# A change to a kernel

A Trainium2 kernel in raw Bass. Each change is traced through the code before it is run; then its result is given, and at the end why.

## The inputs

The reference program's inputs, by name, type and shape:

~~~text
L0_attn_x: float32 [32, 256, 128]
L0_attn_Wq: float32 [128, 128]
L0_attn_bq: float32 [128]
L0_attn_Wk: float32 [128, 128]
L0_attn_bk: float32 [128]
L0_attn_Wv: float32 [128, 128]
L0_attn_bv: float32 [128]
L0_attn_Wo: float32 [128, 128]
L0_attn_bo: float32 [128]
L0_attn_prior_lambda: float32 []
L0_ffn_gate_w: float32 [12, 128]
L0_ffn_expert_bias: float32 [12]
L0_ffn_w1: float32 [8, 256, 128]
L0_ffn_w2: float32 [8, 128, 256]
~~~

## The kernel

This version passes the check below. Parts that the changes do not touch are left out, as marked.

~~~python
from contextlib import ExitStack
import concourse.bass as bass
from concourse import mybir
F32 = mybir.dt.float32
F32R = mybir.dt.float32r
BF16 = mybir.dt.bfloat16
I32 = mybir.dt.int32
ALU = mybir.AluOpType
ACT = mybir.ActivationFunctionType
AX = mybir.AxisListType
P = 128
def wait(eng, sem, value):
    if not (isinstance(value, int) and value <= 0):
        eng.wait_ge(sem, value)
def alone(eng, waits_met):
    eng.sem_inc(waits_met, 1)
def bc(ap, axis, n):
    ap = ap.unsqueeze(axis)
    shape = list(ap.shape)
    shape[axis] = n
    return ap.broadcast_to(shape)
def build(nc, x, wq, bq, wk, bk, wv, bv, wo, bo, lam, gate, ebias, w1, w2, ident, tri, prior, out, reach):
    N, D = x.shape
    E = gate.shape[1]
    FE = w1.shape[1] // 256
    L = prior.shape[0]
    H, HD = 16, 8
    TILES = N // P
    NBATCH = N // L
    G, J = 4, 4
    KT = L // P
    QSCALE = float(HD) ** -0.5
    EPS = 1e-5
    LOWEST = -3.0e38
    SEG = ((0, 8), (8, 8), (16, 16), (32, 16), (48, 16), (0, 16), (16, 16), (32, 16), (48, 8), (56, 8))
    NSEG = len(SEG)
    HALF = 5
    TS = max(n for _, n in SEG)
    GS = 256
    groups = [(2 * n * P + FE * (GS - 1)) // GS for _, n in SEG]
    NG = max(groups)
    SLOTS = NG * GS
    FAR = float(8 * SLOTS)
    MAGIC = float(2 ** 23)
    WE = 1024
    RX, RY = 6, 4
    def through(counts):
        total = [0]
        for c in counts:
            total.append(total[-1] + c)
        return total
# ... lines 52 to 54 left out
    PHASES = {2: (2, 4), 10: (3, 5), 18: (4, 6), 20: (5, None), 26: (6, 7), 30: (7, 8), NBATCH: (8, None)}
    ADDS = {-1: (0, 2, 8), 0: (1, 0, 4), 1: (1, 4, 8), 3: (2, 0, 4), 4: (2, 4, 8), 5: (2, 8, 12), 6: (2, 12, 16),
# ... lines 57 to 59 left out
    def landed(q):
        return sum(32 * SEG[i][1] for i in range(q % 2, q + 1, 2))
    assert D == P and FE * 256 == w1.shape[1] and KT == 2 and G * J == H and E == 12 and FE == 8
    sizes = sorted(set(groups))
    xg_all = {(n, i): nc.dram_tensor(f"xg{n}_{i}", (n * GS, 2 * D), BF16).ap() for n in sizes for i in range(2)}
    yg_all = {(n, i): nc.dram_tensor(f"yg{n}_{i}", (n * GS + 16, D), F32).ap() for n in sizes for i in range(2)}
    xg = [xg_all[n, q % 2] for q, n in enumerate(groups)]
    yg = [yg_all[n, q % 2] for q, n in enumerate(groups)]
    with ExitStack() as ctx:
        def sb(name, shape, dt=F32):
            return ctx.enter_context(nc.sbuf_tensor(name, shape, dt))
        def sem(name):
            return ctx.enter_context(nc.semaphore(name))
# ... lines 73 to 76 left out
        y_back = big[:].rearrange("p (t c d) -> p t c d", c=2, d=D)
        probs = sb("probs", [P, 2, J, 2 * L])
        w_all = sb("w_all", [P, FE * WE], BF16)
        gate_t = sb("gate_t", [P, E])
# ... lines 81 to 153 left out
        lam_b = sb("lam_b", [P, 1])
        prior_f = sb("prior_f", [P, KT, L])
        prior_hi = sb("prior_hi", [P, KT, L], F32R)
        prior_lo = sb("prior_lo", [P, KT, L], F32R)
# ... lines 158 to 163 left out
        a_xt_lo = sb("a_xt_lo", [P, L], BF16)
        q_op = sb("q_op", [P, 2, G, L], BF16)
        k_op = sb("k_op", [P, 2, G, L], BF16)
        q_sel = sb("q_sel", [P, 2, 2 * L], BF16)
# ... lines 168 to 176 left out
        o_lo = sb("o_lo", [P, L], BF16)
        o_b = sb("o_b", [P, KT, D])
        banks = ctx.enter_context(nc.psum_tensor("banks", [P, 8, 512], F32))
        x_in = [sem(f"x_in{s}") for s in range(HALF)]
        consts_in, w1_in, w2_in, gate_in, attn_in = (
            sem("consts_in"), sem("w1_in"), sem("w2_in"), sem("gate_in"), sem("attn_in"))
        zero_in = {k: sem(f"zero_in{k[0]}_{k[1]}") for k in xg_all}
        out_stored = sem("out_stored")
        pool_set, dve_set, pool_split, ffn_ready, tri_ready, attn_ready, attn_pool_ready, bias_turned, bias_ready = (
            sem("pool_set"), sem("dve_set"), sem("pool_split"), sem("ffn_ready"), sem("tri_ready"), sem("attn_ready"),
            sem("attn_pool_ready"), sem("bias_turned"), sem("bias_ready"))
        waits_met = sem("waits_met")
        R = {n: sem(f"r_{n}") for n in (
            "stats_done aggr_done eps_added rstd_done xn_ready xn_turned xtf_ready gate_done hi_done split_done "
            "step gap_ready tanh_ready weights_ready chosen_ready ranked_done ranks_read "
            "owners_ready slots_ready zero_added").split()}
        C = {n: sem(f"c_{n}") for n in (
            "up_done hi_ready lo_ready down_done y_ready").split()}
        scattered = [sem(f"scattered{i}") for i in range(2)]
        cols_in = [sem(f"cols_in{i}") for i in range(RX)]
        y_out = [sem(f"y_out{i}") for i in range(RY)]
        gathered = [sem(f"gathered{t}") for t in range(TS)]
        combined = sem("combined")
        A = {n: sem(f"a_{n}") for n in (
            "stats_done var_ready rstd_ready rstd_step norm_step xn_ready xn_turned xt_hi_ready xt_ready "
            "k_done k_sel_ready k_ready q_done q_sel_ready q_ready v_done v_ready "
            "raw_done max_done max_step cols_ready cols_turned shift_ready "
            "st_done exp_done pv_done ot_ready ot_turned rden_step o_ready "
            "on_turned o_hi_ready o_ready2 proj_done biased x_added").split()}
        def tile_cols(t, n=1):
            return x_all[:, bass.ds(t * D, n * D)]
        block = ctx.enter_context(nc.Block())
        @block.sync
        def _(sp):
            x_tiles = x.rearrange("(n p) d -> p n d", p=P)
            xv = x_all[:].rearrange("p (n d) -> p n d", d=D)
            def load_x(q):
                t0, nt = SEG[q]
                sp.dma_start(xv[:, t0:t0 + nt, :], x_tiles[:, t0:t0 + nt, :]).then_inc(x_in[q], 16)
            load_x(0)
            sp.dma_start(ident_f[:], ident).then_inc(consts_in, 16)
            sp.dma_start(tri_f[:], tri).then_inc(consts_in, 16)
            sp.dma_start(gate_t[:], gate).then_inc(gate_in, 16)
            sp.dma_start(ebias_b[:], ebias.broadcast_to([P, E])).then_inc(gate_in, 16)
            def clear(n, i):
                sp.dma_start(xg_all[n, i].rearrange("(n p) c -> p n c", p=P),
                             bc(zeros[:], 1, 2 * n)).then_inc(zero_in[n, i], 16)
                sp.dma_start(yg_all[n, i][n * GS:n * GS + 16, :], zeros[0:16, :].bitcast(F32)).then_inc(zero_in[n, i], 16)
            load_x(1)
            sp.wait_ge(pool_set, 1)
            clear(sizes[0], 0)
            sp.dma_start(big[:, 0:FE * 256], w1).then_inc(w1_in, 16)
            sp.dma_start(big[:, FE * 256:], w2).then_inc(w2_in, 16)
            clear(sizes[0], 1)
            for n, w in enumerate((wq, wk, wv, wo)):
# ... lines 232 to 236 left out
            sp.dma_start(lam_b[:], lam.broadcast_to([P, 1])).then_inc(attn_in, 16)
            sp.dma_start(prior_f[:], prior.rearrange("(t p) c -> p t c", p=P)).then_inc(attn_in, 16)
            load_x(2)
            clear(sizes[1], 0)
# ... lines 241 to 243 left out
            def load_cols(q, g):
                n = G0[q] + g
                if g == 0:
                    sp.wait_ge(scattered[q % 2], landed(q))
                wait(sp, C["up_done"], n + 1 - RX)
                sp.dma_start_transpose(x_cols[:, n % RX], xg[q][g * GS:(g + 1) * GS, :]).then_inc(cols_in[n % RX], 16)
            def store_y(q, g):
                n = G0[q] + g
                if g == 0 and q >= 2:
                    sp.wait_ge(combined, T0[q - 1])
                wait(sp, C["y_ready"], n + 1)
                rows = yg[q][g * GS:(g + 1) * GS, :]
                sp.dma_start(rows.rearrange("(j p) d -> p j d", p=P), y_rows[:, n % RY]).then_inc(y_out[n % RY], 16)
            def store_out(q):
                t0, nt = SEG[q]
                sp.wait_ge(combined, T0[q + 1])
                sp.dma_start(out_tiles[:, t0:t0 + nt, :], xv[:, t0:t0 + nt, :]).then_inc(out_stored, 16)
            out_tiles = out.rearrange("(n p) d -> p n d", p=P)
            AHEAD = RX + 3
# ... lines 263 to 275 left out
        U, Y, GR, TF = (0, 1), (2, 3), 4, 7
        ST, MX, PV, M = (0, 1), (2, 3), (4, 5), (6, 7)
        RK = 256
        @block.tensor
        def _(pe):
            def turn_tokens(q, k):
                m = K0[q] + k
                wait(pe, R["xn_ready"], m + 1)
                wait(pe, R["xtf_ready"], m)
                for t in range(4):
                    mm = pe.transpose(banks[:, TF, bass.ts(t, P)], xn[:, 4 * k + t, :], ident_f[:])
                mm.then_inc(R["xn_turned"], 1)
            def gate_logits(q, k):
                m = K0[q] + k
                wait(pe, R["xtf_ready"], m + 1)
                if k == 0:
                    wait(pe, R["ranks_read"], q)
                for t in range(4):
                    mm = pe.matmul(banks[:, GR, bass.ts(4 * k + t, E)], xt_f[:, k % 2, bass.ts(t, P)], gate_t[:],
                                   start=True, stop=True)
                mm.then_inc(R["gate_done"], 1)
            def count_ranks(q):
                nt = SEG[q][1]
                wait(pe, R["chosen_ready"], q + 1)
                if q == 0:
                    pe.wait_ge(tri_ready, 1)
                pe.matmul(banks[:, GR, RK:RK + nt * E], tri_h[:], chosen[:, 0:nt * E], start=True, stop=False,
                          skip_group_check=True)
                for k in range(1, nt + 1):
                    mm = pe.matmul(banks[:, GR, RK + k * E:RK + (nt + 1) * E], ones_h[:],
                                   chosen[:, 0:(nt + 1 - k) * E], start=False, stop=k == nt, skip_group_check=True)
                mm.then_inc(R["ranked_done"], 1)
            def route(q):
                nk = SEG[q][1] // 4
                for k in range(nk):
                    turn_tokens(q, k)
                    if k >= 1:
                        gate_logits(q, k - 1)
                gate_logits(q, nk - 1)
                count_ranks(q)
            def load_owner(q, g):
                return pe.value_load(owner[0:1, q % 4, g:g + 1], min_val=0, max_val=(FE - 1) * WE)
            def up(q, g, e):
                n = G0[q] + g
                pe.wait_ge(cols_in[n % RX], 16 * (n // RX + 1))
                wait(pe, C["hi_ready"], n - 1)
                hi, lo = x_cols[:, n % RX, 0, :], x_cols[:, n % RX, 1, :]
                for c in range(2):
                    o = banks[:, U[n % 2], bass.ts(c, GS)]
                    w_hi = w_all[:, bass.ds(e + c * P, P)]
                    w_lo = w_all[:, bass.ds(e + 256 + c * P, P)]
                    pe.matmul(o, w_hi, hi, start=True, stop=False)
                    pe.matmul(o, w_hi, lo, start=False, stop=False)
                    mm = pe.matmul(o, w_lo, hi, start=False, stop=True)
                mm.then_inc(C["up_done"], 1)
            def down(q, g, e):
                n = G0[q] + g
                wait(pe, C["lo_ready"], n + 1)
                wait(pe, C["y_ready"], n - 1)
                for c in range(2):
                    w_hi = w_all[:, bass.ds(e + 512 + c * P, P)]
                    w_lo = w_all[:, bass.ds(e + 768 + c * P, P)]
                    for j in range(2):
                        o = banks[:, Y[n % 2], bass.ts(j, P)]
                        cols = bass.ds(c * GS + j * P, P)
                        pe.matmul(o, h_hi[:, n % 4, cols], w_hi, start=c == 0 and j == 0, stop=False,
                                  skip_group_check=True)
                        pe.matmul(o, h_hi[:, n % 4, cols], w_lo, start=False, stop=False, skip_group_check=True)
                        mm = pe.matmul(o, h_lo[:, n % 4, cols], w_hi, start=False, stop=c == 1, skip_group_check=True)
                mm.then_inc(C["down_done"], 1)
            def experts(q, nxt=None):
                held = {}
                ng = groups[q]
                nk = SEG[nxt][1] // 4 if nxt else 0
                pe.wait_ge(R["owners_ready"], q + 1)
                for g in range(ng + 2):
                    if g < ng:
                        held[g] = load_owner(q, g)
                        up(q, g, held[g])
                    if g >= 2:
                        down(q, g - 2, held.pop(g - 2))
                    if 6 <= g < 6 + nk:
                        turn_tokens(nxt, g - 6)
                    if 7 <= g < 7 + nk:
                        gate_logits(nxt, g - 7)
                    if nk and g == 14:
                        count_ranks(nxt)
            def banks_left(b):
                pe.wait_ge(A["exp_done"], 16 * b)
                pe.wait_ge(A["max_done"], 16 * b + 10 if b < NBATCH else 16 * b)
                pe.wait_ge(A["ot_ready"], 2 * b - 1)
                wait(pe, A["shift_ready"], 2 * b + 1 if b < NBATCH else 2 * b)
                wait(pe, A["biased"], b - 1)
            def banks_back(q, nxt=None):
                pe.wait_ge(C["hi_ready"], G0[q + 1])
                pe.wait_ge(C["y_ready"], G0[q + 1])
                if nxt:
                    pe.wait_ge(R["xtf_ready"], K0[nxt + 1])
                    pe.wait_ge(R["ranks_read"], nxt + 1)
# ... lines 375 to 384 left out
            for which in range(2):
                for g in range(G):
                    mm = pe.matmul(banks[:, M[1], G * which + g:G * which + g + 1],
                                   bias_f[:, which, J * g:J * g + J, :].rearrange("p j c -> p (j c)"),
                                   ident_f[0:1, 0:1], start=True, stop=True)
            mm.then_inc(bias_turned, 1)
            pe.wait_ge(bias_ready, 1)
            def project(o, w_hi, w_lo, g2, done):
                for k in range(2):
                    g = 2 * g2 + k
                    cols = o[:, bass.ts(k, L)]
                    wh = w_hi[:, J * g:J * g + J, :].rearrange("p j c -> p (j c)")
                    wl = w_lo[:, J * g:J * g + J, :].rearrange("p j c -> p (j c)")
                    pe.matmul(cols, wh, a_xt_hi[:], start=True, stop=False)
                    pe.matmul(cols, wh, a_xt_lo[:], start=False, stop=False)
                    mm = pe.matmul(cols, wl, a_xt_hi[:], start=False, stop=True)
                mm.then_inc(done, 1)
            def raw_half(par, v, k):
                gp, qt, j = v // 8, v % 8 // 4, v % 4
                r, g = 32 * j, 2 * gp + k
                return pe.matmul(banks[:, MX[v % 2], bass.ts(k, L)],
                                 q_op[r:r + 32, par, g, bass.ts(qt, P)], k_op[r:r + 32, par, g, :],
                                 start=True, stop=True)
            def score_half(par, u, k):
                gp, kt, j = u // 8, u % 8 // 4, u % 4
                r, g = 32 * j, 2 * gp + k
                return pe.matmul(banks[:, ST[u % 2], bass.ts(k, L)], k_op[r:r + 32, par, g, bass.ts(kt, P)],
                                 q_op[r:r + 32, par, g, :], start=k == 0, stop=True, skip_group_check=True)
            def four_scores(b, par, u, rb, rpar, v):
                if rb is not None:
                    wait(pe, A["q_ready"], 2 * rb + v // 8 + 1)
                    wait(pe, A["k_ready"], 2 * rb + v // 8 + 1)
                if b is not None:
                    wait(pe, A["shift_ready"], 2 * b + u // 8 + 1)
                for k in range(2):
                    for i in range(2):
                        if b is not None:
                            if k == 0:
                                wait(pe, A["exp_done"], 16 * b + u + i - 1)
                            score_half(par, u + i, k)
                        if rb is not None:
                            if k == 0:
                                wait(pe, A["max_done"], 16 * rb + v + i - 1)
                            mm = raw_half(rpar, v + i, k)
                            if k == 1:
                                mm.then_inc(A["raw_done"], 1)
            def add_prior(u):
                kt = u % 8 // 4
                o = banks[:, ST[u % 2], :].rearrange("p (k c) -> p k c", k=2)
                c0, c1 = max(0, kt * P - reach), min(L, kt * P + P + reach)
                pe.matmul(o[:, :, c0:c1], ident_r[:], bc(prior_hi[:, kt, c0:c1], 1, 2),
                          start=False, stop=True, skip_group_check=True)
                mm = pe.matmul(o[:, :, c0:c1], ident_r[:], bc(prior_lo[:, kt, c0:c1], 1, 2),
                               start=False, stop=True, skip_group_check=True)
                mm.then_inc(A["st_done"], 1)
            def weighted(b, par, w):
                gp, kt, k = w // 4, w % 4 // 2, w % 2
                wait(pe, A["exp_done"], 16 * b + 4 * (w // 2) + 4)
                if w == 0:
                    wait(pe, A["v_ready"], b + 1)
                    wait(pe, A["ot_ready"], 2 * b - 1)
                if w == 4:
                    wait(pe, A["ot_ready"], 2 * b)
                for j in range(J):
                    mm = pe.matmul(banks[32 * j:32 * j + 32, PV[gp], bass.ts(k, L)],
                                   v_op[:, par, kt, J * (2 * gp + k) + j, :],
                                   probs[:, w // 2 % 2, j, bass.ts(k, L)],
                                   start=kt == 0 and k == 0, stop=kt == 1, skip_group_check=True)
                mm.then_inc(A["pv_done"], 1)
            def turn_cols(b, par, gp):
                wait(pe, A["cols_ready"], 2 * b + gp + 1)
                o = banks[:, M[1], :].bitcast(BF16)
                for k in range(2):
                    for qt in range(KT):
                        mm = pe.transpose(o[:, bass.ts(2 * k + qt, P)],
                                          max_cols[:, gp, k, qt].rearrange("p j c -> p (j c)"), ident_h[:])
                mm.then_inc(A["cols_turned"], 1)
            def turn(b, par, ahead=True, main=True, behind=True):
                nxt = 1 - par
                for s in range(8):
                    rb, rpar, v = (b, par, 2 * s + 10) if s < 3 else (b + 1, nxt, 2 * s - 6)
                    raws = main if s < 3 else ahead
                    four_scores(b if main else None, par, 2 * s, rb if raws else None, rpar, v)
                    if main:
                        add_prior(2 * s)
                        add_prior(2 * s + 1)
                    if s == 0:
                        if behind:
                            weighted(b - 1, nxt, 6)
                        if ahead:
                            wait(pe, A["xn_ready"], b + 2)
                            wait(pe, A["biased"], b - 1)
                            for t in range(KT):
                                mm = pe.transpose(banks[:, M[0], bass.ts(t, P)], a_xn[:, t, :], ident_f[:])
                            mm.then_inc(A["xn_turned"], 1)
                    if s == 1:
                        if behind:
                            weighted(b - 1, nxt, 7)
                        if ahead:
                            wait(pe, A["shift_ready"], 2 * b + 1)
                            wait(pe, A["xt_ready"], b + 2)
                            project(banks[:, M[1], :], wk_hi, wk_lo, 0, A["k_done"])
                            project(banks[:, M[0], :], wq_hi, wq_lo, 0, A["q_done"])
                    if s == 2:
                        if main:
                            weighted(b, par, 0)
                        if ahead:
                            wait(pe, A["k_ready"], 2 * b + 3)
                            project(banks[:, M[1], :], wk_hi, wk_lo, 1, A["k_done"])
                            wait(pe, A["q_ready"], 2 * b + 3)
                            project(banks[:, M[0], :], wq_hi, wq_lo, 1, A["q_done"])
                    if s == 3:
                        if main:
                            weighted(b, par, 1)
                            if ahead:
                                wait(pe, A["k_ready"], 2 * b + 4)
                            turn_cols(b, par, 1)
                        if ahead:
                            wait(pe, A["q_ready"], 2 * b + 4)
                            for t in range(KT):
                                o = banks[:, M[0], bass.ts(t, P)]
                                pe.matmul(o, a_xt_hi[:, bass.ts(t, P)], wv_hi[:], start=True, stop=False)
                                pe.matmul(o, a_xt_hi[:, bass.ts(t, P)], wv_lo[:], start=False, stop=False)
                                mm = pe.matmul(o, a_xt_lo[:, bass.ts(t, P)], wv_hi[:], start=False, stop=True)
                            mm.then_inc(A["v_done"], 1)
                    if s == 4:
                        if main:
                            weighted(b, par, 2)
                        if behind:
                            wait(pe, A["ot_ready"], 2 * b)
                            wait(pe, A["o_ready2"], b - 1)
                            wait(pe, A["shift_ready"], 2 * b + 2 if main else 2 * b)
                            for qt in range(KT):
                                if qt == 1:
                                    wait(pe, A["v_ready"], b + 2 if ahead else NBATCH)
                                    wait(pe, A["biased"], b - 1)
                                for g in range(G):
                                    mm = pe.transpose(banks[:, M[1 - qt], bass.ts(g, P)],
                                                      ot_sb[:, g, bass.ts(qt, P)], ident_f[:])
                                mm.then_inc(A["ot_turned"], 1)
                    if s == 5:
                        if main:
                            weighted(b, par, 3)
                        if behind:
                            wait(pe, A["o_ready"], 2 * b)
                            for t in range(KT):
                                mm = pe.transpose(banks[:, M[1], bass.ts(t, P)], o_n[:, t, :], ident_f[:])
                            mm.then_inc(A["on_turned"], 1)
                    if s == 6:
                        if main:
                            weighted(b, par, 4)
                        if behind:
                            wait(pe, A["o_ready2"], b)
                            for t in range(KT):
                                o = banks[:, M[0], bass.ts(t, P)]
                                pe.matmul(o, o_hi[:, bass.ts(t, P)], wo_hi[:], start=True, stop=False)
                                pe.matmul(o, o_hi[:, bass.ts(t, P)], wo_lo[:], start=False, stop=False)
                                mm = pe.matmul(o, o_lo[:, bass.ts(t, P)], wo_hi[:], start=False, stop=True)
                            mm.then_inc(A["proj_done"], 1)
                    if s == 7:
                        if ahead:
# ... lines 546 to 548 left out
                            turn_cols(b + 1, nxt, 0)
                        if main:
                            weighted(b, par, 5)
            turn(-1, 1, main=False, behind=False)
            turn(0, 0, behind=False)
            for b in range(1, NBATCH - 1):
# ... lines 555 to 564 left out
            banks_back(q, nxt)
            turn(NBATCH, 0, ahead=False, main=False)
            route(9)
            experts(9)
        @block.scalar
        def _(act):
            def token_cols(q, k):
                m = K0[q] + k
                wait(act, R["xn_turned"], m + 1)
                wait(act, R["gate_done"], m - 1)
                act.activation(xt_f[:, k % 2, :], banks[:, TF, :], ACT.Copy).then_inc(R["xtf_ready"], 1)
            def weigh(q):
                wait(act, R["gap_ready"], q + 1)
                wait(act, R["weights_ready"], q)
                nt = SEG[q][1]
                act.activation(tanh_gap[:, 0:nt], gap[:, 0:nt], ACT.Tanh, scale=0.5).then_inc(R["tanh_ready"], 1)
            def route(q):
                for k in range(SEG[q][1] // 4):
                    token_cols(q, k)
                weigh(q)
            def silu(q, g):
                n = G0[q] + g
                wait(act, C["up_done"], n + 1)
                wait(act, C["lo_ready"], n - 2)
                act.activation(h_f[:, n % 3, :], banks[:, U[n % 2], :], ACT.Silu)
                wait(act, C["down_done"], n - 3)
                act.activation(h_hi[:, n % 4, :], banks[:, U[n % 2], :], ACT.Silu).then_inc(C["hi_ready"], 1)
            def take_y(q, g):
                n = G0[q] + g
                wait(act, C["down_done"], n + 1)
                wait(act, y_out[n % RY], 16 * (n // RY))
                act.activation(y_rows[:, n % RY].rearrange("p j d -> p (j d)"), banks[:, Y[n % 2], 0:GS],
                               ACT.Copy).then_inc(C["y_ready"], 1)
            def experts(q, nxt=None):
                ng = groups[q]
                nk = SEG[nxt][1] // 4 if nxt else 0
                for g in range(ng + 2):
                    if g < ng:
                        silu(q, g)
                    if g >= 2:
                        take_y(q, g - 2)
                    if 6 <= g < 6 + nk:
                        token_cols(nxt, g - 6)
                    if nk and g == 13:
                        weigh(nxt)
            route(0)
            route(1)
            experts(0, 2)
            experts(1, 3)
            act.wait_ge(attn_ready, 1)
            act.wait_ge(bias_ready, 1)
            def low_rows(sel, which, g2):
                for k in range(2):
                    g = 2 * g2 + k
                    i = act.activation(sel[:, g2, bass.ts(k, L)], banks[:, M[which], bass.ts(k, L)], ACT.Identity,
                                       bias=bias_sel[:, which, g:g + 1], scale=neg_lo[:, which:which + 1])
                return i
            def turn(b, par, ahead=True, main=True, behind=True):
                for s in range(8):
                    for u in (2 * s, 2 * s + 1):
                        if main:
                            q = u // 4
                            wait(act, A["st_done"], 16 * b + u + 1)
                            wait(act, A["pv_done"], 8 * b + 2 * q - 2)
                            act.activation(probs[:, q % 2, u % 4, :], banks[:, ST[u % 2], :],
                                           ACT.Exp).then_inc(A["exp_done"], 1)
                    if s == 0 and ahead:
                        wait(act, A["xn_turned"], b + 2)
                        wait(act, A["v_done"], b + 1)
                        act.activation(a_xt_hi[:], banks[:, M[0], 0:L], ACT.Copy).then_inc(A["xt_hi_ready"], 1)
                    if s in (1, 2) and ahead:
                        n = 2 * (b + 1) + s - 1
                        wait(act, A["k_done"], n + 1)
                        wait(act, A["k_ready"], n - 1)
                        low_rows(k_sel, 1, s - 1).then_inc(A["k_sel_ready"], 1)
                        wait(act, A["q_done"], n + 1)
                        wait(act, A["q_ready"], n - 1)
                        low_rows(q_sel, 0, s - 1).then_inc(A["q_sel_ready"], 1)
                    if s == 3 and behind:
                        wait(act, A["pv_done"], 8 * b)
                        wait(act, A["ot_turned"], 2 * b - 2)
                        act.activation(ot_sb[:, 2:4, :].rearrange("p g c -> p (g c)"),
                                       banks[:, PV[1], :], ACT.Copy).then_inc(A["ot_ready"], 1)
                    if s == 5 and behind:
                        wait(act, A["on_turned"], b)
                        wait(act, A["proj_done"], b - 1)
                        act.activation(o_hi[:], banks[:, M[1], 0:L], ACT.Copy).then_inc(A["o_hi_ready"], 1)
                    if s == 6 and main:
                        wait(act, A["pv_done"], 8 * b + 4)
                        wait(act, A["ot_turned"], 2 * b)
                        act.activation(ot_sb[:, 0:2, :].rearrange("p g c -> p (g c)"),
                                       banks[:, PV[0], :], ACT.Copy).then_inc(A["ot_ready"], 1)
            turn(-1, 1, main=False, behind=False)
            turn(0, 0, behind=False)
            for b in range(1, NBATCH - 1):
# ... lines 660 to 663 left out
            experts(*PHASES[NBATCH])
            turn(NBATCH, 0, ahead=False, main=False)
            route(9)
            experts(9)
        @block.gpsimd
        def _(pool):
# ... lines 670 to 675 left out
            pool.iota(first_slot[:], pattern=[[GS, NG]], base=0, channel_multiplier=0,
                      allow_small_or_imprecise_dtypes=True)
            pool.iota(rank[:], pattern=[[-1, E]], base=E, channel_multiplier=0,
                      allow_small_or_imprecise_dtypes=True).then_inc(pool_set, 1)
            pool.memset(neg_half[:], -0.5)
            pool.memset(bias_f[:], 0.0).then_inc(pool_set, 1)
            pool.wait_ge(pool_set, 2)
            pool.memset(bias_f[:, 1, :, 3 * HD:3 * HD + 2], 1.0).then_inc(pool_set, 1)
            def token_root(q):
                pool.wait_ge(R["aggr_done"], q + 1)
                nt = SEG[q][1]
                pool.tensor_scalar(var_eps[:, 0:nt], meanvar[:, 0:nt, 1], EPS, 1.0, ALU.add,
                                   ALU.mult).then_inc(R["eps_added"], 1)
                pool.wait_ge(R["eps_added"], q + 1)
                pool.tensor_tensor(rstd[:, 0:nt], var_eps[:, 0:nt], neg_half[:, 0:nt],
                                   ALU.pow).then_inc(R["rstd_done"], 1)
# ... lines 692 to 704 left out
            def gather_rows(q, t0, t1):
                if t0 == 0:
                    for r in range(RY):
                        pool.wait_ge(y_out[r], 16 * ((G0[q + 1] - r + RY - 1) // RY))
                wait(pool, combined, T0[q] + t1 - TS)
                for t in range(t0, t1):
                    for c in range(2):
                        i = (T0[q] + t) % TS
                        pool.indirect_dma_start(
                            y_back[:, i, c, :], None, yg[q],
                            bass.IndirectOffsetOnAxis(slots[:, q % 4, c, t:t + 1], 0)).then_inc(gathered[i], 16)
            def attention_constants():
                n = [0]
                def done(ins):
                    n[0] += 1
                    ins.then_inc(pool_split, 1)
                    pool.wait_ge(pool_split, n[0])
                def split(hi, lo, src):
                    done(pool.tensor_copy(hi, src))
                    return pool.tensor_tensor(lo, src, hi, ALU.subtract)
                pool.memset(max_cols[:], 0.0)
                pool.memset(v_op[:], 0.0)
# ... lines 727 to 732 left out
                pool.wait_ge(dve_set, 3)
                for src, hi, lo in ((wq_s[:], wq_hi, wq_lo), (wstage[:, 1, :], wk_hi, wk_lo)):
                    s3 = src.rearrange("p (h d) -> p h d", d=HD)
                    for r in range(3):
                        split(hi[:, :, HD * r:HD * r + HD], lo[:, :, HD * r:HD * r + HD], s3)
                split(wv_hi[:], wv_lo[:], wstage[:, 2, :])
                split(wo_hi[:], wo_lo[:], wstage[:, 3, :]).then_inc(attn_pool_ready, 1)
            def root(S, b, n, ve, rs, mv):
                wait(pool, S["var_ready"], b + 1)
                alone(pool, waits_met)
                pool.tensor_scalar(ve[:], mv[:, :, 1], EPS, 1.0, ALU.add, ALU.mult).then_inc(S["rstd_step"], 1)
                wait(pool, S["rstd_step"], b + 1)
                wait(pool, S["xn_ready"], b)
                pool.tensor_tensor(rs[:], ve[:], neg_half[:, 0:n], ALU.pow).then_inc(S["rstd_ready"], 1)
            def norm_apply(S, b, tile0, n, mv, rs, dst):
                wait(pool, S["var_ready"], b + 1)
                wait(pool, S["xn_turned"], b)
                pool.tensor_tensor(dst[:], tile_cols(tile0, n).rearrange("p (t d) -> p t d", d=D),
                                   bc(mv[:, :, 0], 2, D), ALU.subtract).then_inc(S["norm_step"], 1)
                wait(pool, S["norm_step"], b + 1)
                wait(pool, S["rstd_ready"], b + 1)
                pool.tensor_tensor(dst[:], dst[:], bc(rs[:], 2, D), ALU.mult).then_inc(S["xn_ready"], 1)
            def batch_norm(b):
                root(A, b, KT, a_var_eps, a_rstd, a_meanvar)
                norm_apply(A, b, KT * b, KT, a_meanvar, a_rstd, a_xn)
            def scatter_turns(q, b, nb=4):
                for i in range(SEG[q][1] // nb):
                    scatter_rows(q, nb * i, nb * i + nb)
                    if i % 2 == 0:
                        batch_norm(b + 2 + i // 2)
            def gather_turns(q, b, nb=4):
                for i in range(SEG[q][1] // nb):
                    gather_rows(q, nb * i, nb * i + nb)
                    if i % 2 == 0:
                        batch_norm(b + 2 + i // 2)
            def norm_turns(b0, b1):
                for b in range(b0, b1):
                    batch_norm(b + 2)
# ... lines 771 to 810 left out
        def _(dve):
# ... lines 812 to 825 left out
            def link(ins):
                steps[0] += 1
                ins.then_inc(R["step"], 1)
                dve.wait_ge(R["step"], steps[0])
            def token_stats(q, k):
                t0 = SEG[q][0]
                if k == 0 and q < HALF:
                    dve.wait_ge(x_in[q], 16)
                if k == 0 and q >= HALF:
                    dve.wait_ge(A["x_added"], (t0 + SEG[q][1]) // KT)
                for t in range(4 * k, 4 * k + 4):
                    i = dve.bn_stats(stats[:, t, :], tile_cols(t0 + t))
                i.then_inc(R["stats_done"], 1)
            def token_moments(q):
                dve.wait_ge(R["stats_done"], K0[q + 1])
                wait(dve, R["xn_ready"], K0[q])
                for t in range(SEG[q][1]):
                    i = dve.bn_aggr(meanvar[:, t, :], stats[:, t, :])
                i.then_inc(R["aggr_done"], 1)
# ... lines 845 to 860 left out
            def first_choice(q):
                nt = SEG[q][1]
                dve.wait_ge(R["gate_done"], K0[q + 1])
                link(dve.tensor_tensor(logits[:, 0:nt], banks[:, GR, 0:nt * E].rearrange("p (t e) -> p t e", e=E),
                                       bc(ebias_b[:], 1, nt), ALU.add))
                link(dve.tensor_reduce(top0[:, 0:nt], logits[:, 0:nt], AX.X, ALU.max))
                link(dve.tensor_tensor(eq[:, 0:nt], logits[:, 0:nt], bc(top0[:, 0:nt], 2, E), ALU.is_equal))
                link(dve.tensor_tensor(ranked[:, 0:nt], eq[:, 0:nt], bc(rank[:], 1, nt), ALU.mult))
                link(dve.tensor_reduce(first0[:, 0:nt], ranked[:, 0:nt], AX.X, ALU.max))
                link(dve.tensor_tensor(hot0[:, 0:nt], bc(rank[:], 1, nt), bc(first0[:, 0:nt], 2, E), ALU.is_equal))
            def second_choice(q):
                nt = SEG[q][1]
# ... lines 873 to 875 left out
                dve.tensor_tensor(gap[:, 0:nt], top0[:, 0:nt], top1[:, 0:nt], ALU.subtract).then_inc(R["gap_ready"], 1)
                link(dve.tensor_tensor(eq[:, 0:nt], masked[:, 0:nt], bc(top1[:, 0:nt], 2, E), ALU.is_equal))
                link(dve.tensor_tensor(ranked[:, 0:nt], eq[:, 0:nt], bc(rank[:], 1, nt), ALU.mult))
                link(dve.tensor_reduce(first1[:, 0:nt], ranked[:, 0:nt], AX.X, ALU.max))
                link(dve.tensor_tensor(hot1[:, 0:nt], bc(rank[:], 1, nt), bc(first1[:, 0:nt], 2, E), ALU.is_equal))
                wait(dve, R["ranked_done"], q)
                dve.tensor_tensor(chosen[:, 0:nt * E].rearrange("p (t e) -> p t e", e=E), hot0[:, 0:nt], hot1[:, 0:nt],
                                  ALU.add).then_inc(R["chosen_ready"], 1)
            def weights(q):
                nt = SEG[q][1]
                dve.wait_ge(R["tanh_ready"], q + 1)
                dve.tensor_scalar(wts[:, q % 4, 0, 0:nt], tanh_gap[:, 0:nt], 0.25, 0.25, ALU.mult, ALU.add)
                dve.tensor_scalar(wts[:, q % 4, 1, 0:nt], tanh_gap[:, 0:nt], -0.25, 0.25, ALU.mult,
                                  ALU.add).then_inc(R["weights_ready"], 1)
                dve.wait_ge(R["weights_ready"], q + 1)
                dve.scalar_tensor_tensor(z0[:, 0:nt], first0[:, 0:nt], float(E - FE), wts[:, q % 4, 0, 0:nt], ALU.is_le, ALU.mult)
                link(dve.scalar_tensor_tensor(z1[:, 0:nt], first1[:, 0:nt], float(E - FE), wts[:, q % 4, 1, 0:nt],
                                              ALU.is_le, ALU.mult))
                link(dve.tensor_tensor(w_zero[:, 0:nt], z0[:, 0:nt], z1[:, 0:nt], ALU.add))
            def expert_bases(q):
# ... lines 896 to 904 left out
                link(dve.tensor_tensor(ends[:], scan2[:, 4:], scan2[:, 0:FE], ALU.add))
                dve.tensor_tensor(past[:], bc(first_slot[0:1, :], 2, FE), bc(ends[0:1, :], 1, NG), ALU.is_ge)
                link(dve.tensor_tensor(base[:, 0:FE], ends[:], scan0[:, 4:], ALU.subtract))
            def token_slots(q):
# ... lines 909 to 912 left out
                dve.tensor_tensor(slot_e[:, 0:nt], banks[:, GR, RK:RK + nt * E].rearrange("p (t e) -> p t e", e=E),
                                  bc(base[:], 1, nt), ALU.add).then_inc(R["ranks_read"], 1)
                dve.wait_ge(R["ranks_read"], q + 1)
                dve.tensor_tensor(pick0[:, 0:nt], slot_e[:, 0:nt], hot0[:, 0:nt], ALU.mult)
# ... lines 917 to 922 left out
            def add_zero_experts(q, k):
                for t in range(4 * k, 4 * k + 4):
                    xt = tile_cols(SEG[q][0] + t)
                    i = dve.scalar_tensor_tensor(xt, xn[:, t, :], w_zero[:, t:t + 1], xt, ALU.mult, ALU.add)
                i.then_inc(R["zero_added"], 1)
# ... lines 928 to 941 left out
            def combine(q, t):
                n = T0[q] + t
                dve.wait_ge(gathered[n % TS], 32 * (n // TS + 1))
                dve.wait_ge(R["zero_added"], K0[q + 1])
                xt = tile_cols(SEG[q][0] + t)
                link(dve.scalar_tensor_tensor(xt, y_back[:, n % TS, 0, :], wts[:, q % 4, 0, t:t + 1], xt,
                                              ALU.mult, ALU.add))
                dve.scalar_tensor_tensor(xt, y_back[:, n % TS, 1, :], wts[:, q % 4, 1, t:t + 1], xt,
                                         ALU.mult, ALU.add).then_inc(combined, 1)
            def low_part(q, g):
                n = G0[q] + g
                dve.wait_ge(C["hi_ready"], n + 1)
                wait(dve, C["down_done"], n - 3)
                dve.tensor_tensor(h_lo[:, n % 4, :], h_f[:, n % 3, :], h_hi[:, n % 4, :],
                                  ALU.subtract).then_inc(C["lo_ready"], 1)
            def experts(q, nxt=None):
                ng = groups[q]
                nk = SEG[nxt][1] // 4 if nxt else 0
                for g in range(ng):
                    low_part(q, g)
                    if g < nk:
                        token_stats(nxt, g)
                    if nk and g == 4:
                        token_moments(nxt)
                    if 5 <= g < 5 + nk:
                        token_norm(nxt, g - 5)
                    if nk and g == 11:
                        first_choice(nxt)
                    if nk and g == 12:
                        second_choice(nxt)
                    if nk and g == 13:
                        weights(nxt)
                    if nk and g == 14:
                        expert_bases(nxt)
                        token_slots(nxt)
# ... lines 977 to 981 left out
            def done(ins):
                n[0] += 1
                ins.then_inc(dve_set, 1)
                dve.wait_ge(dve_set, n[0])
            wv4 = w_all[:].rearrange("p (e c) -> p e c", c=WE)
            def first_weights():
                dve.wait_ge(w1_in, 16)
                done(dve.tensor_copy(wv4[:, :, 0:256], w1_f))
                dve.tensor_tensor(wv4[:, :, 256:512], w1_f, wv4[:, :, 0:256],
                                  ALU.subtract).then_inc(ffn_ready, 1)
            def second_weights():
                dve.wait_ge(w2_in, 16)
                done(dve.tensor_copy(wv4[:, :, 512:768], w2_f))
                dve.tensor_tensor(wv4[:, :, 768:1024], w2_f, wv4[:, :, 512:768],
                                  ALU.subtract).then_inc(ffn_ready, 1)
                dve.wait_ge(attn_in, 160)
                dve.tensor_scalar(wq_s[:], wstage[:, 0, :], QSCALE, None, ALU.mult).then_inc(dve_set, 1)
                n[0] += 1
            def attention_constants():
# ... lines 1001 to 1006 left out
                iv = ident_f[:].rearrange("p (j c) -> p j c", c=32)
                dve.tensor_reduce(neg_lo[:, 0:1], iv[:, :, HD:2 * HD], AX.XY, ALU.add, negate=True)
                dve.tensor_reduce(neg_lo[:, 1:2], iv[:, :, 2 * HD:3 * HD], AX.XY, ALU.add, negate=True)
                done(dve.tensor_scalar(prior_f[:], prior_f[:], lam_b[:, 0:1], None, ALU.mult))
                done(dve.tensor_copy(prior_hi[:], prior_f[:]))
                dve.tensor_tensor(prior_lo[:], prior_f[:], prior_hi[:].bitcast(F32),
                                  ALU.subtract).then_inc(attn_ready, 1)
            dve.wait_ge(consts_in, 32)
# ... lines 1015 to 1025 left out
            MX, M = (2, 3), (6, 7)
            def batch_stats(b):
                norm_stats(A, b, KT * b, KT, a_stats, a_meanvar)
            def maxima(b, v):
                gp, qt, j = v // 8, v % 8 // 4, v % 4
                wait(dve, A["raw_done"], 16 * b + v + 1)
                wait(dve, A["max_done"], 16 * b + v - 1)
                if v % 8 == 0:
                    wait(dve, A["cols_ready"], 2 * b + gp - 1)
                alone(dve, waits_met)
                for k in range(2):
                    i = dve.tensor_tensor_reduce(dump[:, 2 * (v % 2) + k, :], banks[:, MX[v % 2], bass.ts(k, L)],
                                                 prior_f[:, qt, :], 1.0, LOWEST, ALU.add, ALU.max,
                                                 row_max[:, gp, k, qt, j:j + 1])
                i.then_inc(A["max_done"], 1)
            def columns(b, gp):
                wait(dve, A["max_done"], 16 * b + 8 * gp + 8)
                wait(dve, A["cols_turned"], 2 * b + gp - 1)
                rm = row_max[:, gp].rearrange("p k t j -> p (k t) j")
                mc = max_cols[:, gp].rearrange("p k t j c -> p (k t) j c")
                hi, lo = mc[:, :, :, 3 * HD], mc[:, :, :, 3 * HD + 1]
                dve.tensor_scalar(hi, rm, -1.0, None, ALU.mult).then_inc(A["max_step"], 1)
                wait(dve, A["max_step"], 2 * b + gp + 1)
                dve.scalar_tensor_tensor(lo, rm, -1.0, hi, ALU.mult, ALU.subtract).then_inc(A["cols_ready"], 1)
            def merge(b, par, gp):
                wait(dve, A["cols_turned"], 2 * b + gp + 1)
                wait(dve, A["max_done"], 16 * b + 8 * gp + 8)
                q = q_op[:, par, 2 * gp:2 * gp + 2, :].rearrange("p g c -> p (g c)")
                dve.tensor_tensor(q, banks[:, M[1], :].bitcast(BF16)[:, 0:2 * L], q,
                                  ALU.add).then_inc(A["shift_ready"], 1)
            def operand(kind, dst, sel, b, nxt, g2):
                which = "qk".index(kind)
                wait(dve, A[kind + "_sel_ready"], 2 * (b + 1) + g2 + 1)
                for k in range(2):
                    g = 2 * g2 + k
                    i = dve.scalar_tensor_tensor(dst[:, nxt, g, :], banks[:, M[which], bass.ts(k, L)],
                                                 bias_col[:, which, g:g + 1], sel[:, g2, bass.ts(k, L)],
                                                 ALU.add, ALU.add)
                i.then_inc(A[kind + "_ready"], 1)
            def turn(b, par, ahead=True, main=True, behind=True):
                nxt = 1 - par
                q, t0, t1 = ADDS.get(b, (0, 0, 0))
                for s in range(8):
                    rb, v = (b, 2 * s + 10) if s < 3 else (b + 1, 2 * s - 6)
                    raws = main if s < 3 else ahead
                    if s == 6 and behind:
                        wait(dve, A["o_hi_ready"], b)
                        wait(dve, A["proj_done"], b - 1)
                        dve.tensor_tensor(o_lo[:], banks[:, M[1], 0:L], o_hi[:],
                                          ALU.subtract).then_inc(A["o_ready2"], 1)
                    if raws:
                        maxima(rb, v)
                    if s == 3 and main:
                        merge(b, par, 1)
                    if s == 7 and ahead:
                        merge(b + 1, nxt, 0)
                    if raws:
                        maxima(rb, v + 1)
                    if s == 0 and ahead:
                        wait(dve, A["xt_hi_ready"], b + 2)
                        dve.tensor_tensor(a_xt_lo[:], banks[:, M[0], 0:L], a_xt_hi[:],
# ... lines 1087 to 1099 left out
                    if s == 4 and behind:
                        for qt in range(KT):
                            wait(dve, A["ot_turned"], 2 * (b - 1) + qt + 1)
                            wait(dve, A["on_turned"], b - 1)
                            ov = banks[:, M[1 - qt], :].rearrange("p (h c) -> p h c", c=32)
                            dve.reciprocal(rden[:, qt, :], ov[:, :, HD]).then_inc(A["rden_step"], 1)
                            wait(dve, A["rden_step"], 2 * (b - 1) + qt + 1)
                            dve.tensor_tensor(o_n[:, qt, :].rearrange("p (h d) -> p h d", d=HD), ov[:, :, 0:HD],
                                              bc(rden[:, qt, :], 2, HD), ALU.mult).then_inc(A["o_ready"], 1)
                    if s == 5 and ahead and b + 2 < NBATCH:
                        batch_stats(b + 2)
# ... lines 1111 to 1126 left out
            done(dve.tensor_copy(bias_col[:].rearrange("p w g -> p (w g)"), banks[:, M[1], 0:2 * G]))
            dve.tensor_tensor(bias_sel[:], bias_col[:], bc(neg_lo[:], 2, G), ALU.mult).then_inc(bias_ready, 1)
            combine(0, 0)
            combine(0, 1)
# ... lines 1131 to 1148 left out
def kernel(**inputs):
# ... lines 1150 to 1152 left out
    def f32(name):
        return np.asarray(inputs[name])
    x = f32("L0_attn_x")
    B, L, D = x.shape
    w1, w2 = f32("L0_ffn_w1"), f32("L0_ffn_w2")
    FE, F, _ = w1.shape
# ... lines 1159 to 1180 left out
    args = [nc.dram_tensor(f"in_{k}", v.shape, mybir.dt.from_np(v.dtype), kind="ExternalInput").ap()
            for k, v in arrays.items()]
    out = nc.dram_tensor("out", (B * L, D), F32, kind="ExternalOutput").ap()
# ... lines 1184 to 1188 left out
~~~

## The check

Each version is built for the chip and then run in the instruction-level simulator with its race detector on. The run must end, and the outputs must be finite and agree with the reference within bounds. A version can fail by a data race, a semaphore race, a deadlock, NaN or inf, wrong values, a read of memory that it has not written, or a refusal by the build. The simulator fills memory that was never written with NaN and refuses most reads of bytes that still belong to an earlier tile. The race detector takes semaphore waits and drains, with what follows from them, as order. Queue order serves between TensorE's matmuls and transposes, except in the row-tile case below; on another engine it does not order a compute instruction's write after an earlier compute instruction's read, whatever the distance. It also counts as data races, when nothing orders them, two engines on one PSUM bank and 32-partition quadrant, reads included; two matmuls from different row tiles of one tiling mode into one bank and quadrant; and two Pool instructions in which different Q7 cores both read or both write the same 16 partitions, the cores being counted from each operand's start partition. A wait on an engine's compute instruction covers its earlier compute instructions. Most reads of SBUF or PSUM bytes last written under another tensor's name are refused, padding included.

## Change 1, to the kernel above

~~~diff
--- before.py
+++ after.py
@@ -201,7 +201,7 @@
             "stats_done var_ready rstd_ready rstd_step norm_step xn_ready xn_turned xt_hi_ready xt_ready "
             "k_done k_sel_ready k_ready q_done q_sel_ready q_ready v_done v_ready "
             "raw_done max_done max_step cols_ready cols_turned shift_ready "
-            "st_done exp_done pv_done ot_ready ot_turned rden_step o_ready "
+            "st_done exp_done seed_ready pv_done ot_ready ot_turned rden_step o_ready "
             "on_turned o_hi_ready o_ready2 proj_done biased x_added").split()}
         def tile_cols(t, n=1):
             return x_all[:, bass.ds(t * D, n * D)]
@@ -324,9 +324,9 @@
                     o = banks[:, U[n % 2], bass.ts(c, GS)]
                     w_hi = w_all[:, bass.ds(e + c * P, P)]
                     w_lo = w_all[:, bass.ds(e + 256 + c * P, P)]
-                    pe.matmul(o, w_hi, hi, start=True, stop=False)
-                    pe.matmul(o, w_hi, lo, start=False, stop=False)
-                    mm = pe.matmul(o, w_lo, hi, start=False, stop=True)
+                    pe.matmul(o, w_hi, hi, start=c == 0, stop=False, skip_group_check=True)
+                    pe.matmul(o, w_hi, lo, start=False, stop=False, skip_group_check=True)
+                    mm = pe.matmul(o, w_lo, hi, start=False, stop=True, skip_group_check=True)
                 mm.then_inc(C["up_done"], 1)
             def down(q, g, e):
                 n = G0[q] + g
@@ -409,19 +409,22 @@
                 gp, kt, j = u // 8, u % 8 // 4, u % 4
                 r, g = 32 * j, 2 * gp + k
                 return pe.matmul(banks[:, ST[u % 2], bass.ts(k, L)], k_op[r:r + 32, par, g, bass.ts(kt, P)],
-                                 q_op[r:r + 32, par, g, :], start=k == 0, stop=True, skip_group_check=True)
+                                 q_op[r:r + 32, par, g, :], start=k == 0 and u % 2 == 0, stop=True,
+                                 skip_group_check=True)
             def four_scores(b, par, u, rb, rpar, v):
                 if rb is not None:
                     wait(pe, A["q_ready"], 2 * rb + v // 8 + 1)
                     wait(pe, A["k_ready"], 2 * rb + v // 8 + 1)
                 if b is not None:
                     wait(pe, A["shift_ready"], 2 * b + u // 8 + 1)
+                    wait(pe, A["exp_done"], 16 * b + u)
+                    wait(pe, A["seed_ready"], 8 * b + u // 2 + 1)
                 for k in range(2):
-                    for i in range(2):
+                    for i in (1, 0):
                         if b is not None:
-                            if k == 0:
-                                wait(pe, A["exp_done"], 16 * b + u + i - 1)
-                            score_half(par, u + i, k)
+                            mm = score_half(par, u + i, k)
+                            if k == 1 and i == 1:
+                                mm.then_inc(A["st_done"], 1)
                         if rb is not None:
                             if k == 0:
                                 wait(pe, A["max_done"], 16 * rb + v + i - 1)
@@ -467,7 +470,6 @@
                     four_scores(b if main else None, par, 2 * s, rb if raws else None, rpar, v)
                     if main:
                         add_prior(2 * s)
-                        add_prior(2 * s + 1)
                     if s == 0:
                         if behind:
                             weighted(b - 1, nxt, 6)
@@ -619,15 +621,24 @@
                     i = act.activation(sel[:, g2, bass.ts(k, L)], banks[:, M[which], bass.ts(k, L)], ACT.Identity,
                                        bias=bias_sel[:, which, g:g + 1], scale=neg_lo[:, which:which + 1])
                 return i
+            def seed(b, s):
+                wait(act, A["exp_done"], 16 * b + 2 * s - 1)
+                kt = s % 4 // 2
+                act.activation(banks[:, ST[1], :].rearrange("p (k c) -> p k c", k=2), bc(prior_f[:, kt, :], 1, 2),
+                               ACT.Copy).then_inc(A["seed_ready"], 1)
             def turn(b, par, ahead=True, main=True, behind=True):
                 for s in range(8):
-                    for u in (2 * s, 2 * s + 1):
-                        if main:
-                            q = u // 4
-                            wait(act, A["st_done"], 16 * b + u + 1)
-                            wait(act, A["pv_done"], 8 * b + 2 * q - 2)
-                            act.activation(probs[:, q % 2, u % 4, :], banks[:, ST[u % 2], :],
+                    if main and s == 0:
+                        seed(b, 0)
+                    if main:
+                        q = s // 2
+                        wait(act, A["pv_done"], 8 * b + 2 * q - 2)
+                        for i in (1, 0):
+                            wait(act, A["st_done"], 16 * b + 2 * s + 2 - i)
+                            act.activation(probs[:, q % 2, 2 * (s % 2) + i, :], banks[:, ST[i], :],
                                            ACT.Exp).then_inc(A["exp_done"], 1)
+                        if s < 7:
+                            seed(b, s + 1)
                     if s == 0 and ahead:
                         wait(act, A["xn_turned"], b + 2)
                         wait(act, A["v_done"], b + 1)
~~~

### Trace

**Step 1. Hunks in order.**
- Names: a new semaphore, `seed_ready`.
- `up`: `start=c == 0` in bank `U[n % 2]` (0 or 1), so the second half no longer clears bits.
- `score_half`: `start` only for even `u` (bank 0). Odd `u` (bank 1) never starts.
- `four_scores`: new waits on `exp_done` and `seed_ready`; the old per-`i` `exp_done` wait is gone; `for i in (1, 0)` replaces `range(2)`; the odd score increments `st_done`. The same loop holds `raw_half` (banks `MX` = 2, 3) and `raw_done`.
- PE `turn`: `add_prior(2 * s + 1)` is removed.
- ACT: `seed` writes bank 1 from `prior_f`; the exps run odd first.

**Step 2. Are bank 1's written bits set when the seed is used?** The Trainium skill's PSUM page says that engine writes never touch the bits, and that a start clears a whole bank. `up` now writes c=0 with start (clear, then set columns 0..255), and c=1 without it (bits clear, so overwrite and set 256..511). All 128 output partitions are covered. The scores of `turn(0, 0)` come after `experts(0, 2)` and `experts(1, 3)`, whose 2 x NG groups include odd `n`. No later printed matmul starts bank 1 except `up`, which always ends with every column set. The odd scores add to the seed.

**Step 3. Is the seed correct and legal?** ACT writes F32 to PSUM from F32 SBUF, [P, 2, 256] on both sides. `kt = s % 4 // 2` equals `u % 8 // 4` for u = 2s: s=0 gives 0, s=3 gives 1, s=7 gives 1. `prior_f` has had its lambda multiply before `attn_ready`, which ACT waits for. The reach window of `add_prior` is narrower than the full seed, but the DVE maxima already use the full `prior_f`.

**Step 4. Is the seed ordered after bank 1's readers?** `seed(b, s+1)` waits for `exp_done` 16b+2s+1. The odd exp of step s is now the first of its pair, and its count is 16b+2s+1, so that wait covers it. `seed(b, 0)` waits for 16b-1, the count of the odd exp of the previous step 7. After an FFN phase the last reader of bank 1 may be `silu` on ACT. The last `take_y` waits for `down_done`; `down` waited for `lo_ready`, and `low_part` for `hi_ready`, so that silu is covered. Going back, `banks_left` waits for `exp_done` 16b, and there is no seed after step 7.

**Step 5. Are the odd scores ordered with exp?** PE waits for `exp_done` 16b+u, meaning both exps of the earlier pair, and for `seed_ready` 8b+u/2+1. Seeds run 8 per batch, so for b=0 they are 1 at u=0, 4 at u=6 and 8 at u=14. The counts agree. `st_done` goes first to the odd score (k=1, i=1), giving 16b+2s+1, then to `add_prior(2s)`, giving 16b+2s+2. ACT waits for 2s+2-i, that is 2s+1 for i=1 and 2s+2 for i=0. The swap is matched here.

**Step 6. Could the stricter waits deadlock?** PE step s needs the exps of step s-1. These need `pv_done` 8b+2q-2 with q=(s-1)//2. At s=7, q=3 and the need is 8b+4, from `weighted` w=3, issued in step 5. At s=1, q=0 and the need is 8b-2, from w=5 of the earlier batch. ACT's other work of step s-2 takes PE results of step s-2 or before: `k_done` in s=1, `on_turned` in s=5. No cycle is seen in the printed lines, though parts of DVE's `turn` are left out.

**Step 7. Is the raw path also matched to the swapped order?** The raw code shares the loop:
`mm = raw_half(rpar, v + i, k)` and `if k == 1: mm.then_inc(A["raw_done"], 1)`.
The first use is `turn(-1, 1, main=False, behind=False)` at s=3: rb=0, v=0. PE issues:
- k=0, i=1: raw(1,0) into bank 3, columns 0..255
- k=0, i=0: raw(0,0) into bank 2, columns 0..255
- k=1, i=1: raw(1,1) into bank 3, columns 256..511, `raw_done` = 1
- k=1, i=0: raw(0,1) into bank 2, columns 256..511, `raw_done` = 2

DVE calls `maxima(rb, v)` and then `maxima(rb, v + 1)`. `maxima(0, 0)` does `wait(dve, A["raw_done"], 16 * b + v + 1)`, a wait for 1. It then reads `banks[:, MX[v % 2], bass.ts(k, L)]` for k=0 and 1: all of bank 2. The value 1 comes from raw(1,1), which covers earlier PE instructions but not raw(0,1), issued later. Raw(0,1) still has to write the half that DVE reads.

**Step 8. Does anything else order raw(0,1) before that read?** DVE's second wait there is `max_done` 16b+v-1, its own counter. `cols_ready` is DVE's own too, and `alone` only increments. In the other direction, PE's wait before raw v is `max_done` v-1, placed at k=0, which concerns earlier maxima. So neither direction is closed: PE's write of bank 2 and DVE's read of bank 2 are unordered, on the same bytes and quadrants.

Middle trip: b=1, s=5, v=4, rb=2. The `raw_done` values are 37 after raw(5,1) and 38 after raw(4,1), and DVE waits for 37 to read v=4. Last trip: s=2, v=14: the first increment makes 16b+15, and DVE waits for 16b+15 before reading v=14, while raw(14,1) is still to come. The fault repeats in every pair.

`maxima(v+1)` waits for the second increment and is sound. The PE wait at i=1, `max_done` 16rb+v, needs only earlier pairs, so it does not deadlock.

**Step 9. Could another failure show before the race?** The k=0 reduction on DVE runs before the k=1 one reads columns 256..511, and raw(0,1) is one short matmul behind the increment. The data is therefore probably in place in time, and values would likely be right. Even k=0 touches bank 2 while raw(0,1) may write that bank, which itself counts as a conflict. A detector going by waits reports it whatever the timing.

**Step 10. Weighing.** The seeding, the bits, `st_done` and the exp order hold. The reversed loop also reversed the raw scores, while DVE still takes the first `raw_done` increment of a pair as the even one. This is certain on every schedule and is met in the first attention turn. The forecast is a data race on PSUM bank 2 between the raw-score matmul and `tensor_tensor_reduce`.

Verdict before the run: it fails with a data race (chance of passing: 4 in 100).

### Result

The version failed with a data race.

~~~text
PsumBankConflict: PSUM bank conflict (core 0): DVE READ(banks) and the earlier PE WRITE(banks) both use PSUM bank 2, partitions 0-31, and nothing orders them: the earlier instruction is PE instruction #726 and engine DVE is only synchronized with PE instructions through #725.
Prior Instruction I-3451 :  PE Matmult out=[dt.float32@banks_set+1280:[[4096, 128], [1, 256]]] in=[dt.bfloat16@k_op_set+256:[[2048, 32], [1, 256]], dt.bfloat16@q_op_set+256:[[2048, 32], [1, 128]]] start_tensor_calc=True stop_tensor_calc=True tile_size=(32, 128) tile_position=(0, 0)  update:S[a_raw_done]++1
Current Instruction I-32076 : DVE TENSOR_TENSOR_REDUCE_ADD_MAX out=[dt.bfloat16@dump_set:[[1024, 128], [1, 256]], dt.float32@row_max_set:[[32, 128], [1, 1]]] in=[dt.float32@banks_set+1024:[[4096, 128], [1, 256]], dt.float32@prior_f_set:[[512, 128], [1, 256]], -300000000000000000000000000000000000000, 1] isa_opcode=174 verify=True op_name=TENSOR_TENSOR_REDUCE_ADD_MAX rd1_en=True subdim=0 shape=CustomDveShape.TTSS imm2=0.0 row=1 perf_max=0 stateful=False 
~~~

## Trying a fix

Step 7 found this fault: write +1280 is `raw_half` for v=0, k=1, PE #726; read +1024 is DVE's k=0 half of bank 2; #725 carried the first `raw_done`. The repair must restore even-first raw scores while `score_half` stays odd-first, keeping DVE's counts and the exp order.

~~~diff
--- before.py
+++ after.py
@@ -421,8 +421,8 @@
                     wait(pe, A["seed_ready"], 8 * b + u // 2 + 1)
                 for k in range(2):
-                    for i in (1, 0):
+                    for i in range(2):
                         if b is not None:
-                            mm = score_half(par, u + i, k)
-                            if k == 1 and i == 1:
+                            mm = score_half(par, u + 1 - i, k)
+                            if k == 1 and i == 0:
                                 mm.then_inc(A["st_done"], 1)
                         if rb is not None:
~~~

Raw v now gives `raw_done` 16rb+v+1 and raw v+1 gives the next count, so each `maxima` waits for its own bank's last write. The odd score still gives `st_done` 16b+2s+1 before `add_prior(2s)`. The remaining risk is a fault the early stop hid: the seed's accumulation onto bits left by `up`, or a cycle through left-out lines. The printed counts and bank reuse agree, so a pass is likely. Chance of passing: 86 in 100.

The patched version passed the check.

The run confirms that even-first raw scores with odd-first softmax scores pass the whole check; the patched version was not run on a chip. The patch cures the fault by restoring the matmul order that DVE's counts assume. It adds no wait and gives up nothing of the change: the seed, the start flags and the odd-first exp stay. No other printed place shows the same slip. The forecast's chance of a cycle partly concerned left-out lines.

## Why change 1 failed

The deciding rule, stated by the check, is that two engines on one PSUM bank and quadrant must be ordered by semaphore waits or drains, and a wait covers only the counted instruction and those before it, with what follows from them. Before the change, `for i in range(2)` gave the even raw score the first increment of each pair. The Trainium skill's PSUM page describes the same collision as a hardware error with wrong reads, so a chip is exposed too, if the accesses overlap in time (not run).

The trace in hindsight. Step 7 decided it by numbering the four raw matmuls against `raw_done`, and step 8 excluded every other wait. Step 9 also foresaw the reported pair, the k=0 read against raw(0,1).

Step 2 is false in "2 x NG groups": segments 0 and 1 hold 8 tiles, giving (2048 + 2040) // 256 = 15 groups each, 30 in all, while `NG` is 23. Odd `n` is still included, so its conclusion stands.

Step 9's "values would likely be right" was a timing guess that the runs do not settle. Step 6 rested partly on left-out DVE lines. The patched version keeps the seed, the start flags and the stricter waits, and its pass settles those doubts for the simulator only.

To carry over. When a change reverses a loop that issues two interleaved streams, check each stream's counting semaphore separately: a consumer that takes the first increment as one particular item must still get that item first, or its wait must be changed to count the increment that now covers the item.
